# A change to a kernel

A Trainium2 kernel in raw Bass. Each change is traced through the code before it is run; then its result is given, and at the end why.

## The inputs

From the reference program:

~~~python
kernel_name = 'mk_xattn_ffn_d1_seqx_r4_8e2e26'
~~~

The reference program's inputs, by name, type and shape:

~~~text
x: float32 [4, 512, 256]
ctx_768: float32 [4, 512, 192]
L0_xattn_Wq: float32 [256, 256]
L0_xattn_bq: float32 [256]
L0_xattn_Wk: float32 [192, 256]
L0_xattn_bk: float32 [256]
L0_xattn_Wv: float32 [192, 256]
L0_xattn_bv: float32 [256]
L0_ffn_Wr: float32 [8, 256]
L0_ffn_W1: float32 [8, 1024, 256]
L0_ffn_b1: float32 [8, 1024]
L0_ffn_W2: float32 [8, 256, 1024]
L0_ffn_b2: float32 [8, 256]
~~~

## The kernel

This version passes the check below. Parts that the changes do not touch are left out, as marked.

~~~python
import math
from contextlib import ExitStack
import concourse.bass as bass
from concourse import mybir
F32 = mybir.dt.float32
F16 = mybir.dt.float16
BF16 = mybir.dt.bfloat16
I32 = mybir.dt.int32
ALU = mybir.AluOpType
ACT = mybir.ActivationFunctionType
AX = mybir.AxisListType
P = 128
B, LQ, D = 4, 512, 256
# ... lines 14 to 18 left out
QT = LQ // P
KT = LK // P
NT = B * QT
# ... lines 22 to 28 left out
ROW = D + META
# ... lines 30 to 39 left out
MINI = -(-((B - 2) * LQ - FIRST_E * (P - 1)) // P)
EARLY = -(-(2 * (B - 1) * LQ - MINI * P - E * (TR - 1)) // TR)
# ... lines 42 to 72 left out
def projection_order():
# ... lines 74 to 80 left out
    for b in range(1, B - 1):
# ... lines 82 to 84 left out
    b = B - 1
# ... lines 86 to 90 left out
def build(nc, x, ctxT, WqT, bq, WkT, WvB, WrT, W1T, b1, W2T, b2, rows, out):
    uses = projection_order()
    with ExitStack() as ctx:
        def psum(name, shape, dt=F32):
            return ctx.enter_context(nc.psum_tensor(name, shape, dt))
        def sem(name):
            return ctx.enter_context(nc.semaphore(name))
# ... lines 98 to 104 left out
        before = sb("before", [P, P], BF16)
# ... lines 106 to 132 left out
        nextrow = sb("nextrow", [P, B + 1, E])
# ... lines 134 to 154 left out
        send = [sb(f"send{k}", [P, QT, ROW]) for k in range(2)]
# ... lines 156 to 168 left out
        place = sb("place", [P, B, 2, QT], I32)
        xm = sb("xm", [P, MB, 2, META])
        gates = sb("gates", [P, 4, 2])
        attn = ExitStack()
        def sa(name, shape, dt=F32):
            return sb(name, shape, dt, attn)
        staged = sa("staged", [P, RING, DC * M])
        qT = sa("qT", [P, DC, LQ])
        v_sb = sa("v_sb", [P, KT, D])
        probs = sa("probs", [P, 2, LK])
        probsT = sa("probsT", [P, 2, KT, P])
        bq_sb = sa("bq_sb", [P, DC])
        qb_sb = sa("qb_sb", [P, 2])
        b1q = sa("b1q", [P, E, MC])
        negmax = sa("negmax", [P, NT])
        rowsum = sa("rowsum", [P, NT])
        rowinv = sa("rowinv", [P, NT])
        ctx_sb = [w[:, e, :].bitcast(F32).rearrange("p (c n) -> p c n", c=2) for w, e in ((w1h, E - 2), (w2l, E - 1))]
        x_sb = [x_own[:]] + [w[:, e, :].bitcast(F32).rearrange("p (q d) -> p q d", q=QT) for w, e in ((w2h, E - 2), (w1h, E - 1))]
        stages = [staged[:, k, :] for k in range(RING)]
        stages.append(w2l[:, E - 3:E - 1, :].rearrange("p a n -> p (a n)").bitcast(F32))
        xn = w2h[:, E - 1, :].bitcast(F32).rearrange("p (q d) -> p q d", q=QT)
        wqT_sb = w1h[:, E - 1, 0:M].bitcast(F32).rearrange("p (c n) -> p c n", c=DC)
        wkT_sb = w1h[:, E - 1, M:2 * M].bitcast(F32).rearrange("p (c n) -> p c n", c=DC)
        wv_sb = w1l[:, E - 1, 0:M].bitcast(F32).rearrange("p (c n) -> p c n", c=2)
        a_sb = w1l[:, E - 1, M:2 * M].bitcast(F32).rearrange("p (c n) -> p c n", c=DC)
        attn.close()
        moe = ExitStack()
        def sm(name, shape, dt=F32):
            return sb(name, shape, dt, moe)
        gh = sm("gh", [P, 2, MC, TR], F16)
        b2_sb = sm("b2_sb", [P, E, D])
        y1 = sm("y1", [P, 2, D])
        y2 = sm("y2", [P, 2, 2, D])
        late_hot = sm("late_hot", [P, LATE, SEG])
        unused = sm("unused", [P, DC * M - 6 * D - LATE * SEG])
        g = sm("g", [P, MC, TR])
        xT = sm("xT", [P, XB, 2 * DC, TR], F16)
        gl = sm("gl", [P, 2, MC, TR], F16)
        late_row, late_end = (sm(name, [P, LATE, SEG]) for name in ("late_row", "late_end"))
        moe.close()
        proj = [psum(f"proj{i}", [P, 512]) for i in range(2)]
        s_ps = [psum(f"s_ps{i}", [P, 512]) for i in range(2)]
        t_ps = [psum(f"t_ps{i}", [P, 512]) for i in range(2)]
        o_ps = [psum(f"o_ps{i}", [P, 512]) for i in range(2)]
        h_ps = [s_ps[0], s_ps[1], t_ps[0], t_ps[1]]
        y_ps = o_ps
        wqk_in = sem("wqk_in")
        wv_in = sem("wv_in")
        ones_row = sem("ones_row")
        wr_in = sem("wr_in")
        b_in = sem("b_in")
        x_in = [sem(f"x_in{i}") for i in range(XBUF)]
        ctx_in = [sem(f"ctx_in{i}") for i in range(2)]
        b2_in = sem("b2_in")
        prep = sem("prep")
        busy_set = sem("busy_set")
        consts = sem("consts")
        qb_ready = sem("qb_ready")
        b1q_ready = sem("b1q_ready")
        proj_full = sem("proj_full")
        proj_free = [sem(f"proj_free{i}") for i in range(2)]
        stats1_ready = sem("stats1_ready")
        stats2_ready = sem("stats2_ready")
        ln_var = sem("ln_var")
        ln_rstd = sem("ln_rstd")
        xn_ready = sem("xn_ready")
        ln2_var = sem("ln2_var")
        ln2_rstd = sem("ln2_rstd")
        xn2_ready = sem("xn2_ready")
        s_full = sem("s_full")
        max_ready = sem("max_ready")
        p_ready = sem("p_ready")
        t_full = sem("t_full")
        pt_ready = sem("pt_ready")
        inv_ready = sem("inv_ready")
        o_full = sem("o_full")
        x2_ready = sem("x2_ready")
        gap_ready = sem("gap_ready")
        ratio_ready = sem("ratio_ready")
        row_split = sem("row_split")
# ... lines 250 to 256 stand in the diff
        down_ready = sem("down_ready")
        high_ready = sem("high_ready")
        low_ready = sem("low_ready")
        chain = sem("chain")
        tables_ready = sem("tables_ready")
        spare_set = sem("spare_set")
        stored = sem("stored")
        added = sem("added")
        xt_in = [sem(f"xt_in{i}") for i in range(XB)]
        meta_in = [sem(f"meta_in{i}") for i in range(MB)]
        h_full = sem("h_full")
        g_ready = sem("g_ready")
        gs_ready = sem("gs_ready")
        y_full = sem("y_full")
        y_ready = sem("y_ready")
        g_high = sem("g_high")
        y_biased = sem("y_biased")
        gated = sem("gated")
        warmed = sem("warmed")
        def bank_of(*use):
            return proj[uses[use] % 2]
        def unit_tiles(u):
            e = u // 2
            return (w1h[:, e, :], w1l[:, e, :]) if u % 2 == 0 else (w2h[:, e, :], w2l[:, e, :])
        def rows_in(t):
            return 16 * (t // XB + 1)
        def metas_in(t):
            return 16 * (t // MB + 1)
        def split_of(t, m):
            return GROUPS[t] + m // chunks(t) + 1
        block = ctx.enter_context(nc.Block())
        @block.sync
        def _(sp):
            def load_unit(u):
                earlier = [k for k in range(u) if STAGE[k] == STAGE[u]]
                if earlier:
                    sp.wait_ge(low_ready, earlier[-1] + 1)
                src = W1T[u // 2] if u % 2 == 0 else W2T[u // 2]
                c = DC if u % 2 == 0 else MC
                sp.dma_start(stages[STAGE[u]].rearrange("p (c n) -> p c n", c=c),
                             src.rearrange("(c p) n -> p c n", p=P)).then_inc(staged_in[STAGE[u]], 16)
            def load_ctx(b):
                if b >= 2:
                    sp.wait_ge(s_full, QT * (b - 1))
                sp.dma_start(ctx_sb[b % 2][:, 0, :], ctxT[b, 0:P, :]).then_inc(ctx_in[b % 2], 16)
                sp.dma_start(ctx_sb[b % 2][0:TXT2, 1, :], ctxT[b, P:TXT, :]).then_inc(ctx_in[b % 2], 16)
            def load_x(b):
                if b >= XBUF:
                    sp.wait_ge(xn2_ready, b - XBUF + 1)
                    sp.wait_ge(stored, 16 * (b - XBUF + 1))
                sp.dma_start(x_sb[b % XBUF], x[b].rearrange("(t p) d -> p t d", p=P)).then_inc(x_in[b % XBUF], 16)
            load_x(0)
            sp.dma_start(wqT_sb[:, :, 0:D], WqT.rearrange("(c p) n -> p c n", p=P)).then_inc(wqk_in, 16)
            sp.dma_start(wkT_sb[:, :, 0:FEAT], WkT.rearrange("(c p) n -> p c n", p=P)).then_inc(wqk_in, 16)
            load_ctx(0)
            sp.dma_start(wv_sb[:, 0, :], WvB[0:P, :]).then_inc(wv_in, 16)
            sp.dma_start(wv_sb[0:FEAT - P, 1, :], WvB[P:FEAT, :]).then_inc(wv_in, 16)
            load_unit(0)
            load_unit(1)
            load_x(1)
            sp.dma_start(wr_sb[:], WrT.rearrange("(c p) n -> p c n", p=P)).then_inc(wr_in, 16)
            load_unit(2)
            load_unit(3)
            load_ctx(1)
            load_unit(4)
            sp.wait_ge(proj_full, uses["qb", 0, 0] + 1)
            load_x(2)
            for u in range(5, UNITS):
                load_unit(u)
                if u == 6:
                    load_ctx(2)
                if u == 8:
                    load_x(3)
                if u == 10:
                    load_ctx(3)
            def load_rows(t):
                if t >= XB:
                    sp.wait_ge(h_full, GROUPS[t - XB + 1])
                if t >= MB:
                    sp.wait_ge(added, 16 * BEFORE[t - MB + 1])
                slot, wide = TILES[t], width(t)
                first = sp.value_load(row_of[0:1, slot:slot + 1], min_val=0, max_val=E * REGION - wide)
                sp.dma_start_transpose(xT[:, t % XB, :, 0:wide],
                                       rows[bass.ds(first, wide), 0:D].bitcast(F16)).then_inc(xt_in[t % XB], 16)
                sp.dma_start(xm[:, t % MB, 0:halves(t), :],
# ... lines 342 to 362 stand in the diff
            sp.wait_ge(stored, 16 * B)
            sp.wait_ge(added, 16 * BEFORE[NTILES])
        @block.gpsimd
        def _(pool):
            nc.gpsimd.memset(busy[:], 1.0).then_inc(busy_set, 1)
            nc.gpsimd.memset(ident[:], 0.0).then_inc(prep, 1)
            nc.gpsimd.memset(ones[:], 1.0).then_inc(prep, 1)
            nc.gpsimd.memset(send[0][:], 0.0).then_inc(prep, 1)
            nc.gpsimd.memset(ones32[:], 1.0)
            nc.gpsimd.memset(half[:], -0.5)
            nc.gpsimd.memset(euler[:], math.e)
            nc.gpsimd.memset(none[:], 0.0)
            nc.gpsimd.memset(again[:], 0.0)
            nc.gpsimd.memset(sq[:], 0.0)
            nc.gpsimd.memset(warm[:], 0.0)
            nc.gpsimd.memset(slot_min[:, PAIRS:LATE], float(PAIRS))
            nc.gpsimd.memset(slot_wide[:, 0:PAIRS], float(TR))
            nc.gpsimd.memset(slot_wide[:, PAIRS:LATE], float(P))
            exact = dict(allow_small_or_imprecise_dtypes=True)
            nc.gpsimd.iota(spare[:], pattern=[[P, 2]], base=N, channel_multiplier=1).then_inc(prep, 1)
            pool.wait_ge(prep, 4)
            nc.gpsimd.tensor_copy(send[0][:, 0:2, ROW - 1:ROW].bitcast(I32),
                                  spare[:].unsqueeze(2)).then_inc(prep, 1)
            nc.gpsimd.affine_select(out=ident[:], in_=ident[:], compare_op=ALU.not_equal, fill=1.0, base=0,
                                    pattern=[[-1, P]], channel_multiplier=1)
            nc.gpsimd.affine_select(out=before[:], in_=ones[:], compare_op=ALU.is_gt, fill=0.0, base=0,
                                    pattern=[[1, P]], channel_multiplier=-1)
            nc.gpsimd.iota(rank8[:], pattern=[[0, QT], [-1, E]], base=E, channel_multiplier=0, **exact)
            nc.gpsimd.iota(token[:], pattern=[[P, NT]], base=0, channel_multiplier=1)
            nc.gpsimd.iota(slot_no[:], pattern=[[1, EARLY]], base=0, channel_multiplier=0, **exact)
            nc.gpsimd.iota(slot_row[:], pattern=[[TR, EARLY]], base=0, channel_multiplier=0, **exact)
            nc.gpsimd.iota(slot_min[:, 0:PAIRS], pattern=[[1, PAIRS]], base=0, channel_multiplier=0, **exact)
            nc.gpsimd.iota(slot_add[:], pattern=[[1, LATE]], base=0, channel_multiplier=0, **exact)
            nc.gpsimd.iota(expert_no[:], pattern=[[1, E]], base=0, channel_multiplier=0, **exact)
            nc.gpsimd.iota(seg_no[:], pattern=[[1, SEG]], base=0, channel_multiplier=0, **exact)
            nc.gpsimd.iota(lane[:], pattern=[[P, 2]], base=0, channel_multiplier=1, **exact)
            nc.gpsimd.iota(base[:], pattern=[[REGION, E]], base=TR, channel_multiplier=0, **exact).then_inc(consts, 1)
            pool.wait_ge(consts, 1)
            def rsqrt(which, b, var, done):
                pool.wait_ge(var, b + 1)
                nc.gpsimd.tensor_tensor(rstd[:, which, b * QT:(b + 1) * QT], vare[:, which, b * QT:(b + 1) * QT],
                                        half[:, b * QT:(b + 1) * QT], ALU.pow).then_inc(done, 1)
# ... lines 405 to 416 stand in the diff
                if not last:
                    rsqrt(0, b + 1, ln_var, ln_rstd)
                if not b:
                    pool.wait_ge(prep, 5)
                    for e in range(E):
                        pool.dma_start(rows[e * REGION:e * REGION + TR, :].rearrange("(h p) d -> p h d", p=P),
                                       send[0][:, 0:2, :]).then_inc(pads_set, 16)
                    pool.dma_start(out[N:N + TR, :].rearrange("(h p) d -> p h d", p=P),
# ... lines 425 to 436 stand in the diff
                    if r == 0:
                        pool.wait_ge(added, 16 * (BEFORE[t] + r))
                    pool.indirect_dma_start(out=out, out_offset=bass.IndirectOffsetOnAxis(
                                                ap=xm[:, t % MB, r, META - 1:META].bitcast(I32), axis=0),
                                            in_=y2[:, t % 2, r, :], in_offset=None, compute_op=ALU.add).then_inc(added, 16)
            second_over_first(B - 1)
            pool.wait_ge(stored, 16 * (B - 1))
            pool.wait_ge(spare_set, 16)
            scatter(0)
# ... lines 446 to 453 stand in the diff
            for t in range(2, FIRST_LATE):
                scatter(t)
            pool.wait_ge(stored, 16 * B)
            for t in range(FIRST_LATE, NTILES):
                scatter(t)
        @block.tensor
        def _(pe):
            pe.wait_ge(busy_set, 1)
            for k in range(WARM):
                nc.tensor.matmul(o_ps[0][:], busy[:, 0:P], busy[:], start=True, stop=True)
            def begin(use):
                n = uses[use]
                if n >= 2:
                    pe.wait_ge(proj_free[n % 2], n // 2)
                return proj[n % 2]
            def taken(use):
                pe.wait_ge(proj_free[uses[use] % 2], uses[use] // 2 + 1)
            def fold():
                pe.wait_ge(wqk_in, 32)
                for c in range(DC):
                    bank = begin(("a", 0, c))
                    for k in range(DC):
                        i = nc.tensor.matmul(bank[:, 0:FEAT], wqT_sb[:, k, c * P:(c + 1) * P], wkT_sb[:, k, 0:FEAT],
                                             start=(k == 0), stop=(k == DC - 1))
                    i.then_inc(proj_full, 1)
                pe.wait_ge(b_in, 32)
                bank = begin(("qb", 0, 0))
                for c in range(2):
                    for k in range(DC):
                        i = nc.tensor.matmul(bank[0:PART[c], c:c + 1], wkT_sb[:, k, c * P:c * P + PART[c]], bq_sb[:, k:k + 1],
                                             start=(k == 0), stop=(k == DC - 1))
                i.then_inc(proj_full, 1)
            def values(b, chunks=range(KT)):
                if b == 0:
                    pe.wait_ge(wv_in, 32)
                    pe.wait_ge(ones_row, 2)
                pe.wait_ge(ctx_in[b % 2], 32 * (b // 2 + 1))
                for k in chunks:
                    bank = begin(("v", b, k))
                    for t in range(2):
                        i = nc.tensor.matmul(bank[:, 0:D], ctx_sb[b % 2][0:PART[t], t, k * P:(k + 1) * P],
                                             wv_sb[0:PART[t], t, :], start=(t == 0), stop=(t == 1))
                    i.then_inc(proj_full, 1)
            def turn_rows(name, b, src):
                for c in range(DC):
                    bank = begin((name, b, c))
                    for q in range(QT):
                        i = nc.tensor.transpose(bank[:, q * P:(q + 1) * P], src[:, q, c * P:(c + 1) * P], ident[:])
                    i.then_inc(proj_full, 1)
            def turn_x(b):
                if b == 0:
                    pe.wait_ge(consts, 1)
                pe.wait_ge(xn_ready, b + 1)
                turn_rows("xt", b, xn)
            def queries(b):
                if b == 0:
                    pe.wait_ge(qb_ready, 1)
                taken(("xt", b, 0))
                taken(("xt", b, 1))
                for c in range(2):
                    bank = begin(("q", b, c))
                    for t in range(DC):
                        i = nc.tensor.matmul(bank[0:PART[c], 0:LQ], a_sb[:, t, c * P:c * P + PART[c]], normT[:, t, :],
                                             start=(t == 0), stop=(t == DC - 1))
                    i.then_inc(proj_full, 1)
            def scores(b, q):
                n = QT * b + q
                if q == 0:
                    taken(("q", b, 0))
                    taken(("q", b, 1))
                if n >= 2:
                    pe.wait_ge(p_ready, n - 1)
                for c in range(DC):
                    i = nc.tensor.matmul(s_ps[n % 2][:, 0:LK], qT[0:PART[c], c, q * P:(q + 1) * P], ctx_sb[b % 2][0:PART[c], c, :],
                                         start=(c == 0), stop=(c == DC - 1))
                i.then_inc(s_full, 1)
            def turn_probs(b, q):
                n = QT * b + q
                pe.wait_ge(p_ready, n + 1)
                if n >= 2:
# ... lines 534 to 612 left out
            for b in range(1, B - 1):
# ... lines 614 to 686 left out
            b = B - 1
# ... lines 688 to 745 left out
        def _(act):
# ... lines 747 to 771 left out
            def square(u):
                if u == UNITS - 1:
                    act.wait_ge(xn_ready, B)
                    act.wait_ge(proj_full, uses["xt", B - 1, 1] + 1)
# ... lines 776 to 780 left out
            def high(u):
                if u == UNITS - 2:
                    act.wait_ge(stored, 16 * (B - 1))
# ... lines 784 to 839 left out
            for b in range(1, B - 1):
# ... lines 841 to 890 left out
            b = B - 1
# ... lines 892 to 913 left out
            turned_rows("x2t", b)
            high(u + 3)
            store(b)
            take_logits(b)
            gelu(1, 1, e1)
            for t in range(MINI, NTILES):
                if t == FIRST_LATE:
                    act.wait_ge(tables_ready, 3)
                e = expert(t)
                for s in range(groups(t)):
                    gelu(t, s, e)
        @block.vector
        def _(dve):
            links = [0]
            at = {}
            def mark(name, ins):
                links[0] += 1
                ins.then_inc(chain, 1)
                at[name] = links[0]
            def after(name):
                dve.wait_ge(chain, at[name])
            def link(ins):
                links[0] += 1
                ins.then_inc(chain, 1)
                dve.wait_ge(chain, links[0])
            def set_out():
                dve.wait_ge(b_in, 32)
                dve.wait_ge(consts, 1)
                link(nc.vector.tensor_tensor(b1q[:], b1_sb[:], b1_sb[:], ALU.mult))
                link(nc.vector.tensor_scalar(b1q[:], b1q[:], 4.0, None, ALU.mult))
                nc.vector.tensor_reduce(sq[:].rearrange("p (e k) c -> p e k c", k=2)[:, :, 0, 1], b1q[:], AX.X,
                                        ALU.add).then_inc(b1q_ready, 1)
                nc.vector.tensor_copy(rest2[:], base[:])
                link(nc.vector.tensor_copy(nextrow[:, 0, :], base[:]))
            def query_bias():
                n = uses["qb", 0, 0]
                dve.wait_ge(proj_full, n + 1)
                nc.vector.tensor_scalar(qb_sb[:, 0:1], proj[n % 2][:, 0:1], SCALE, None, ALU.mult).then_inc(qb_ready, 1)
                nc.vector.tensor_scalar(qb_sb[0:PART[1], 1:2], proj[n % 2][0:PART[1], 1:2], SCALE, None,
                                        ALU.mult).then_inc(proj_free[n % 2], 1)
            def first_value(k):
                n = uses["v", 0, k]
                dve.wait_ge(proj_full, n + 1)
                nc.vector.tensor_copy(v_sb[:, k, :], proj[n % 2][:, 0:D]).then_inc(proj_free[n % 2], 1)
            def aggregate(which, b):
                dve.wait_ge((stats1_ready, stats2_ready)[which], QT * (b + 1))
                for q in range(QT):
                    i = nc.vector.bn_aggr(mv[:, which, QT * b + q, :], stats[:, which, QT * b + q, :])
                mark("moments", i)
            def add_eps(which, b):
                after("moments")
                tiles = slice(QT * b, QT * (b + 1))
                nc.vector.tensor_scalar(vare[:, which, tiles], mv[:, which, tiles, 1], EPS, None,
                                        ALU.add).then_inc((ln_var, ln2_var)[which], 1)
            def normal(which, b, q, dst, src):
                n = QT * b + q
                return nc.vector.tensor_scalar(dst, src, mv[:, which, n, 0:1], rstd[:, which, n:n + 1],
                                               ALU.subtract, ALU.mult)
            def ln1_moment(b, q):
                if q == 0:
                    dve.wait_ge(x_in[b % XBUF], 16 * (b // XBUF + 1))
                nc.vector.bn_stats(stats[:, 0, QT * b + q, :], x_sb[b % XBUF][:, q, :]).then_inc(stats1_ready, 1)
            def ln1_apply(b, q):
                if q == 0:
                    dve.wait_ge(ln_rstd, b + 1)
                    if b:
                        dve.wait_ge(proj_full, uses["xt", b - 1, 1] + 1)
                i = normal(0, b, q, xn[:, q, :], x_sb[b % XBUF][:, q, :])
                if q == QT - 1:
                    i.then_inc(xn_ready, 1)
            def ln2_apply(b):
                dve.wait_ge(ln2_rstd, b + 1)
                if b:
                    dve.wait_ge(proj_full, uses["x2t", b - 1, 1] + 1)
                    dve.wait_ge(row_split, 2 * b)
                for q in range(QT):
                    i = normal(1, b, q, xn2[:, q, :], x_sb[b % XBUF][:, q, :])
                i.then_inc(xn2_ready, 1)
            def halves_of(b):
                return (send[b % 2][:, :, k * (D // 2):(k + 1) * (D // 2)].bitcast(F16) for k in range(2))
# ... lines 994 to 1000 stand in the diff
                high, rest = halves_of(b)
                nc.vector.tensor_copy(high, xn2[:]).then_inc(row_split, 1)
            def rows_low(b):
                dve.wait_ge(row_split, 2 * b + 1)
                high, rest = halves_of(b)
                nc.vector.tensor_tensor(rest, xn2[:], high, ALU.subtract).then_inc(row_split, 1)
            def row_max(b, q):
                n = QT * b + q
                dve.wait_ge(s_full, n + 1)
                nc.vector.tensor_reduce(negmax[:, n:n + 1], s_ps[n % 2][:, 0:LK], AX.X, ALU.max,
                                        negate=True).then_inc(max_ready, 1)
            def invert(b, q):
                n = QT * b + q
                dve.wait_ge(p_ready, n + 1)
                nc.vector.reciprocal(rowinv[:, n:n + 1], rowsum[:, n:n + 1]).then_inc(inv_ready, 1)
            def residual(b, q):
                n = QT * b + q
                dve.wait_ge(inv_ready, n + 1)
                dve.wait_ge(o_full, n + 1)
                nc.vector.scalar_tensor_tensor(out=x_sb[b % XBUF][:, q, :], in0=o_ps[n % 2][:, 0:D], scalar=rowinv[:, n:n + 1],
                                               in1=x_sb[b % XBUF][:, q, :], op0=ALU.mult, op1=ALU.add).then_inc(x2_ready, 1)
            def ln2_moment(b, q):
                n = QT * b + q
                dve.wait_ge(x2_ready, n + 1)
                nc.vector.bn_stats(stats[:, 1, n, :], x_sb[b % XBUF][:, q, :]).then_inc(stats2_ready, 1)
            def scale_bounds(e):
                n = uses["sum", e, 0]
                both = slice(2 * e, 2 * e + 2)
                sums = proj[n % 2][:, 0:2]
                dve.wait_ge(proj_full, n + 1)
                if e == 0:
                    mark("b1_sum", nc.vector.tensor_copy(b1_sum[:], proj[n % 2][:, 2:2 + UNITS]))
                nc.vector.tensor_scalar(bound[:, both, 0], sums, 2.0, 2.0 ** -100, ALU.mult, ALU.max)
                after("b1_sum")
                nc.vector.scalar_tensor_tensor(out=bound[:, both, 1], in0=sums, scalar=4.0 * D,
                                               in1=b1_sum[:, both], op0=ALU.mult, op1=ALU.add).then_inc(proj_free[n % 2], 1)
            def scale_power(e):
                n = uses["sum", e, 0]
                both = slice(2 * e, 2 * e + 2)
                dve.wait_ge(proj_free[n % 2], n // 2 + 1)
                mark("power", nc.vector.tensor_scalar(power[:, both, :], bound[:, both, :].bitcast(I32), 24, None,
                                                      ALU.logical_shift_right))
            def scale_up(e):
                both = slice(2 * e, 2 * e + 2)
                after("power")
                nc.vector.tensor_scalar(up[:, both, :], power[:, both, :], -2.0 ** 23, 205 * 2.0 ** 23, ALU.mult,
                                        ALU.add).then_inc(scale_ready, 1)
            def scales_down():
                after("power")
                nc.vector.tensor_scalar(down[:], power[:], 2.0 ** 23, 49 * 2.0 ** 23, ALU.mult, ALU.add).then_inc(down_ready, 1)
            def scales_undo():
                dve.wait_ge(down_ready, 1)
                pairs_of = down[:].bitcast(F32).rearrange("p (e k) c -> p e k c", k=2)
                nc.vector.tensor_tensor(undo[:], pairs_of[:, :, 0, 1], pairs_of[:, :, 1, 0], ALU.mult).then_inc(down_ready, 1)
            def low(u, k):
                dve.wait_ge(high_ready, u + 1)
                hi, lo = unit_tiles(u)
                n = slice(k * M, (k + 1) * M)
                i = nc.vector.scalar_tensor_tensor(out=lo[:, n], in0=stages[STAGE[u]][:, n], scalar=up[:, u, 0:1].bitcast(F32),
                                                   in1=hi[:, n], op0=ALU.mult, op1=ALU.subtract)
                if k:
                    i.then_inc(low_ready, 1)
            def wide(a):
                return a.unsqueeze(2).to_broadcast([P, QT, E])
            first_one, second_one = picks[:, 0], picks[:, 1]
            def extra(b):
                return send[b % 2][:, :, D:ROW]
            def route_top(b):
                n = uses["logits", b, 0]
                dve.wait_ge(proj_free[n % 2], n // 2 + 1)
                mark("top", nc.vector.tensor_reduce(top[:], lg[:], AX.X, ALU.max))
            def route_less(b):
                after("top")
                mark("less_top", nc.vector.tensor_tensor(less_top[:], lg[:], wide(top[:]), ALU.subtract))
            def route_first_at(b):
                after("less_top")
                mark("first_at", nc.vector.scalar_tensor_tensor(out=first_at[:], in0=less_top[:], scalar=0.0, in1=rank8[:],
                                                                op0=ALU.is_equal, op1=ALU.mult))
            def route_first8(b):
                after("first_at")
# ... lines 1081 to 1129 left out
            def place_next(b):
# ... lines 1131 to 1133 left out
                ahead = nextrow[:, b, :].unsqueeze(1).to_broadcast([P, QT, E])
                mark("next_at", nc.vector.tensor_tensor(next_at[:], bank[:, 0:QT * E].rearrange("p (q e) -> p q e", e=E),
                                                        ahead, ALU.add))
# ... lines 1137 to 1154 left out
            def first_have():
                counted(B - 3)
                mark("have", nc.vector.tensor_tensor(have[:, first], nextrow[:, B - 2, first], base[:, first], ALU.subtract))
# ... lines 1158 to 1202 left out
            def early_have():
                counted(B - 2)
                after("early_row")
                mark("have", nc.vector.tensor_tensor(have[:], nextrow[:, B - 1, :], rest2[:], ALU.subtract))
# ... lines 1207 to 1242 left out
            def late_table():
                end = nextrow[:, B, :]
# ... lines 1245 to 1265 left out
            def late_rows():
                end = nextrow[:, B, :]
# ... lines 1268 to 1336 left out
            for b in range(1, B - 1):
# ... lines 1338 to 1446 left out
            b = B - 1
# ... lines 1448 to 1588 left out
def kernel(x, ctx_768, L0_xattn_Wq, L0_xattn_bq, L0_xattn_Wk, L0_xattn_bk, L0_xattn_Wv, L0_xattn_bv,
# ... lines 1590 to 1615 left out
    return r.results[0]["out"][:N].reshape(B, LQ, D)
~~~

## The check

Each version is built for the chip and then run in the instruction-level simulator with its race detector on. The run must end, and the outputs must be finite and agree with the reference within bounds. A version can fail by a data race, a semaphore race, a deadlock, NaN or inf, wrong values, a read of memory that it has not written, or a refusal by the build. The simulator fills memory that was never written with NaN and refuses most reads of bytes that still belong to an earlier tile.

## Change 1, to the kernel above

~~~diff
--- before.py
+++ after.py
@@ -250,7 +250,7 @@
         pads_set = sem("pads_set")
         chosen_ready = sem("chosen_ready")
         gate_ready = sem("gate_ready")
-        sent = [sem(f"sent{i}") for i in range(2)]
+        sent = [sem(f"sent{i}") for i in range(4)]
         staged_in = [sem(f"staged_in{i}") for i in range(RING + 1)]
         squared = sem("squared")
         scale_ready = sem("scale_ready")
@@ -342,21 +342,22 @@
                              rows[bass.ds(first, wide), D:ROW].rearrange("(h p) d -> p h d", p=P)).then_inc(meta_in[t % MB], 16)
             sp.wait_ge(tables_ready, 1)
             sp.wait_ge(pads_set, 16 * E)
-            for i in range(2):
-                sp.wait_ge(sent[i], 16 * QT * 2)
+            for i in range(4):
+                sp.wait_ge(sent[i], 16 * QT)
             sp.wait_ge(s_full, QT * B)
             load_rows(0)
             load_rows(1)
             sp.wait_ge(tables_ready, 2)
-            sp.wait_ge(sent[0], 16 * QT * 4)
+            for i in range(2):
+                sp.wait_ge(sent[i], 16 * QT * 2)
             load_rows(MINI)
             sp.wait_ge(low_ready, UNITS - 1)
             sp.dma_start(b2_sb[:], b2.partition_broadcast(P)).then_inc(b2_in, 16)
             for t in range(MINI + 1, FIRST_LATE):
                 load_rows(t)
             sp.wait_ge(tables_ready, 3)
-            for i in range(2):
-                sp.wait_ge(sent[i], 16 * QT * 4)
+            for i in range(4):
+                sp.wait_ge(sent[i], 16 * QT * 2)
             for t in range(FIRST_LATE, NTILES):
                 load_rows(t)
             sp.wait_ge(spare_set, 16)
@@ -405,12 +406,16 @@
             def second_over_first(b):
                 pool.wait_ge(gap_ready, b + 1)
                 nc.gpsimd.tensor_tensor(ratio[:], euler[:], gap[:], ALU.pow).then_inc(ratio_ready, 1)
-            def send_rows(b, k, tiles=range(QT)):
+            def send_rows(b, k, tiles=range(QT), paced=False):
                 pool.wait_ge(gate_ready, b + 1)
                 pool.wait_ge(row_split, 2 * (b + 1))
                 for q in tiles:
+                    landing = sent[2 * (b % 2) + q % 2]
+                    ahead = (k * QT + q) // 2
+                    if paced and ahead:
+                        pool.wait_ge(landing, 16 * (QT * (b // 2) + ahead))
                     pool.indirect_dma_start(out=rows, out_offset=bass.IndirectOffsetOnAxis(ap=place[:, b, k, q:q + 1], axis=0),
-                                            in_=send[b % 2][:, q, :], in_offset=None).then_inc(sent[b % 2], 16)
+                                            in_=send[b % 2][:, q, :], in_offset=None).then_inc(landing, 16)
             rsqrt(0, 0, ln_var, ln_rstd)
             for b in range(B):
                 last = b == B - 1
@@ -425,12 +430,14 @@
                                    send[0][:, 0:2, 0:D]).then_inc(spare_set, 16)
                 if b:
                     second_over_first(b - 1)
-                    send_rows(b - 1, 0)
+                    send_rows(b - 1, 0, paced=last)
                 if not last:
                     rsqrt(1, b, ln2_var, ln2_rstd)
-                if b:
-                    send_rows(b - 1, 1)
+                    if b:
+                        send_rows(b - 1, 1)
+            send_rows(B - 2, 1, range(0, 2), paced=True)
             rsqrt(1, B - 1, ln2_var, ln2_rstd)
+            send_rows(B - 2, 1, range(2, QT), paced=True)
             def scatter(t):
                 for r in range(halves(t)):
                     pool.wait_ge(y_ready, BEFORE[t] + r + 1)
@@ -446,8 +453,9 @@
             for k in range(2):
                 for q in range(0, QT, 2):
                     if k or q:
-                        landed = 2 * QT * ((B - 1) // 2) + QT * k + q
-                        pool.wait_ge(sent[(B - 1) % 2], 16 * landed)
+                        landed = QT * ((B - 1) // 2) + (QT * k + q) // 2
+                        for i in range(2):
+                            pool.wait_ge(sent[2 * ((B - 1) % 2) + i], 16 * landed)
                     send_rows(B - 1, k, range(q, q + 2))
                 if k == 0:
                     scatter(1)
@@ -994,7 +1002,8 @@
             def rows_high(b):
                 dve.wait_ge(xn2_ready, b + 1)
                 if b >= 2:
-                    dve.wait_ge(sent[b % 2], 32 * QT * (b // 2))
+                    for i in range(2):
+                        dve.wait_ge(sent[2 * (b % 2) + i], 16 * QT * (b // 2))
                 if b == 0:
                     dve.wait_ge(pads_set, 16 * E)
                     dve.wait_ge(spare_set, 16)
~~~

### Trace

1. The hunks in order.
 - Allocation: `sent` grows from 2 to 4 semaphores.
 - SP: the three groups of `sent` waits before `load_rows(0)`, `load_rows(MINI)` and `load_rows(FIRST_LATE)` are renumbered.
 - Pool `send_rows`: the increment moves to `sent[2 * (b % 2) + q % 2]`, and an optional wait `paced` is added.
 - Pool loop: the k=0 sends of batch 2 become paced. The k=1 sends of batch 2 leave the loop and are split around `rsqrt(1, B - 1, ...)`.
 - Pool tail: the landed waits between pairs of batch 3 go to two semaphores.
 - DVE `rows_high`: one wait becomes two.
 No tile, PSUM bank or shape changes.

2. Increments per semaphore. LQ=512 and P=128 give QT=4; B=4. One batch sends k=0,1 and q=0..3, which is 8 indirect DMAs of 16 each. Before, they all went to `sent[b % 2]`: 128 per batch, 256 at the end. Now q=0,2 go to the even index and q=1,3 to the odd, 4 DMAs each: 64 per batch. Batches 0 and 2 use sent[0] and sent[1]; batches 1 and 3 use sent[2] and sent[3]. Each ends at 128, provided every send is still issued exactly once.

3. Is every send issued once? At b=0 there is none. At b=1, `send_rows(b - 1, 0, paced=last)` sends batch 0 k=0, and the nested `if b:` sends k=1. At b=2 the same happens for batch 1. At b=3 `last` is true: batch 2 k=0 goes out paced, and the `if not last` body is skipped. After the loop, `send_rows(B - 2, 1, range(0, 2), paced=True)` and `range(2, QT)` send batch 2 k=1, q=0,1 and q=2,3. The tail sends batch 3 in pairs over both k. That makes 32 sends with none missing and none doubled. The rsqrt(1, .) calls run for b=0,1,2 inside and for 3 outside, once each.

4. The paced waits, for b=2: `16 * (QT * (b // 2) + ahead)` with b//2=1.
 - k=0: q=0 and q=1 have ahead=0, so no wait. q=2 has ahead=1 and waits sent[0] >= 80, which is 64 from batch 0 plus q=0. q=3 waits sent[1] >= 80.
 - k=1: q=0 has ahead=2 and waits sent[0] >= 96, which is 64 plus (k0,q0) and (k0,q2). q=1 waits the same on sent[1]. q=2 and q=3 wait 112, which adds (k1,q0) or (k1,q1).
 Every threshold equals exactly what earlier sends on that semaphore deliver, so none is out of reach.

5. Can a partial fill from another DMA meet such a wait? The Trainium skill's DMA page warns that two DMAs in flight on one semaphore can fill each other's count. During paced batch 2, each of sent[0] and sent[1] has one DMA outstanding, since the next waits for the full count of the previous one. The base of 64 must be complete before the first batch 2 send: `send_rows` waits `row_split >= 2 * (b + 1)` = 6, whose increments follow `rows_high(2)` on DVE, which now waits `sent[2 * (b % 2) + i], 16 * QT * (b // 2)` = 64 for both i. So batch 2 cannot add before batch 0 has fully landed. The partial-fill question does not arise there.

6. Batches 0 and 1 are unpaced, with four DMAs in flight on one semaphore. The waits that observe them are SP's 64 and DVE's 64, each the full sum of all four. No intermediate value is waited on, and the next increments on that semaphore are held behind the DVE wait. A count of 64 therefore means all four completed.

7. Batch 3 in the tail. `landed = QT * ((B - 1) // 2) + (QT * k + q) // 2` with (B-1)//2=1: k=0,q=2 gives 5, or 80; k=1,q=0 gives 6, or 96; k=1,q=2 gives 7, or 112. The loop waits on sent[2] and sent[3]. After the pair q=0,1, each has 64+16=80; after four sends 96; after six 112. The inner `send_rows` leaves paced false, so no further wait applies. The first pair needs no wait: `rows_high(3)` ensured 64 on both before row_split reached 8. Thresholds and deliveries agree.

8. SP waits. First group: all four >= 64, so batches 0 and 1 have landed, which is what `16 * QT * 2` = 128 meant on two semaphores. Second: sent[0] and sent[1] >= 128, so batch 2 has landed, formerly 256 on sent[0]. Third: all four >= 128, everything landed. The loops test both of the pair. The rows read by each load stage have the same landed set behind them as before.

9. SBUF reuse of `send[b % 2]`. Batch 2 overwrites send[0], read by the eight DMAs of batch 0; four are counted on sent[0] and four on sent[1]. `rows_high` waits for both before `tensor_copy(high, xn2[:])`. Batch 3 does likewise with sent[2] and sent[3]. Both indices are present. After batch 3 the printed code has no further write to send.

10. Does the split around `rsqrt(1, B - 1, ln2_var, ln2_rstd)` close a cycle? Pool now stalls at `ln2_var >= 4` with batch 2 k=1, q=2,3 still unsent. Who needs those two? Only SP's 128 on sent[0] and sent[1], before `load_rows(MINI)`, and later stages. ln2_var's fourth increment comes from `add_eps(1, 3)`, which follows bn_stats of batch 3's residual and the attention of batch 3. Its loads, `load_x(3)`, `load_ctx(3)` and the weight units, stand on SP before the first wait on `sent`. `rows_high(3)` needs only batch 1's 64. The middle of the ACT and PE programs is left out, but no printed line ties ln2_var to batch 2's rows. Moving work past rsqrt thus adds no edge back to itself.

11. And the six sends now ahead of that rsqrt? They wait for gate_ready 3, row_split 6 and completed DMAs. The former code had all eight sends of batch 2 before the same rsqrt, so gate_ready 3 already preceded it; the added pacing depends only on DMAs already issued. Then `scatter(0)` waits y_ready for tile 0, fed by `load_rows(0)`, which needs batches 0 and 1 only. All batch 2 sends precede scatter in Pool order. No loop appears.

12. Does a reader rely on ln2_rstd 4 to know batch 2 was issued? ln2_rstd guards `rstd` in `ln2_apply`. rsqrt writes rstd from vare and half; the two late sends read place and send[0]. These are disjoint buffers, and place has its own slice per batch and k. DRAM `rows` reads go by `sent`, as in step 8.

13. Builder limits. Two semaphores are added; the printed list comes to fewer than 100 against the 256 that the overview page of the Trainium skill gives. The indirect DMA operands are unchanged, and `landing` is an ordinary semaphore handle. Fewer descriptors of batch 2 are in flight at once.

14. Weighing. The riskiest access is DVE's overwrite of `send[0]` in `rows_high(2)`, closed by its waits of 64 on both sent[0] and sent[1]. Next is the rsqrt split, closed by SP issuing batch 3's inputs ahead of every `sent` wait. All thresholds are reachable and exact. What remains is left-out code that could also use `sent`; nothing printed points to it. The forecast is a pass.

Verdict before the run: it passes the check (chance of passing: 93 in 100).

### Result

The version passed the check. It also gave the right result on a Trainium2 chip.

## Why change 1 passed

A near version failed with a semaphore race:

~~~text
SemaphoreRace: Pool (I-792) waits for semaphore $141 sent0 >= 144, which can be met by Pool (I-786) (incremented it to 144) and also by Pool (I-789) (incremented it to 160): on hardware the wait may pass after either.
~~~

From that version to this one (the hunks that bear on the fault; 3 others are left out):

~~~diff
--- before.py
+++ after.py
@@ -251,5 +251,5 @@
         chosen_ready = sem("chosen_ready")
         gate_ready = sem("gate_ready")
-        sent = [sem(f"sent{i}") for i in range(2)]
+        sent = [sem(f"sent{i}") for i in range(4)]
         staged_in = [sem(f"staged_in{i}") for i in range(RING + 1)]
         squared = sem("squared")
@@ -410,9 +411,10 @@
                 pool.wait_ge(row_split, 2 * (b + 1))
                 for q in tiles:
-                    behind = k * QT + q - 1
-                    if paced and behind > 0:
-                        pool.wait_ge(sent[b % 2], 16 * (2 * QT * (b // 2) + behind))
+                    landing = sent[2 * (b % 2) + q % 2]
+                    ahead = (k * QT + q) // 2
+                    if paced and ahead:
+                        pool.wait_ge(landing, 16 * (QT * (b // 2) + ahead))
                     pool.indirect_dma_start(out=rows, out_offset=bass.IndirectOffsetOnAxis(ap=place[:, b, k, q:q + 1], axis=0),
-                                            in_=send[b % 2][:, q, :], in_offset=None).then_inc(sent[b % 2], 16)
+                                            in_=send[b % 2][:, q, :], in_offset=None).then_inc(landing, 16)
             rsqrt(0, 0, ln_var, ln_rstd)
             for b in range(B):
@@ -1000,5 +1003,6 @@
                 dve.wait_ge(xn2_ready, b + 1)
                 if b >= 2:
-                    dve.wait_ge(sent[b % 2], 32 * QT * (b // 2))
+                    for i in range(2):
+                        dve.wait_ge(sent[2 * (b % 2) + i], 16 * QT * (b // 2))
                 if b == 0:
                     dve.wait_ge(pads_set, 16 * E)
~~~

The place most easily broken is the paced sending of batch 2. The near version kept all eight DMAs of a batch on `sent[b % 2]` and waited for `16 * (2 * QT * (b // 2) + behind)` with `behind = k * QT + q - 1`. For k=0, q=2 that is 16 * 9 = 144, while two DMAs, q=0 and q=1, had been issued on sent0 above the base of 128. The message names this: the wait for `sent0 >= 144` can be met by I-786 or by I-789, so it does not show which DMA finished.

The passing version alternates: `landing = sent[2 * (b % 2) + q % 2]`, and the wait for `16 * (QT * (b // 2) + ahead)` asks for everything issued so far on that semaphore: 80, 96, 112. Two DMAs may still be in flight, but on different semaphores. The base of 64 is complete because `rows_high` waits for both semaphores before `row_split` can release batch 2.

The deciding rule, that a wait must not be satisfiable by an increment that it did not count and that is ordered neither after the wait nor after the increments it counted, is the one behind the message; the DMA page of the Trainium skill supports it with one semaphore per in-flight slot. The version also gave the right result on the chip.

The trace in hindsight. The forecast was right. Steps 4 and 5 decided it: each paced threshold equals the sum of all earlier sends on its semaphore, and the base of 64 is held by `rows_high`. Recounted, 80, 96 and 112 hold, as do the tail's 80, 96 and 112 and the final 128. Step 10 rested partly on left-out ACT and PE lines and said so; the pass settles that no deadlock arose from the rsqrt split. Step 14's doubt about unseen uses of `sent` is settled for the check as well.

To carry over. When DMAs are paced with more than one in flight, check that each wait asks for the full sum issued so far on its semaphore, unless the increments it leaves out are ordered after those it counts, giving overlapping DMAs separate semaphores where a wait must tell them apart, and recount every other waiter on them.
